# Destination of the elementwise result in the score row-max reduction of a cross-attention plus MoE FFN kernel

A Trainium2 kernel in raw Bass, reviewed for correctness before it was run.

## The reference

~~~python
import numpy as np
import jax
import jax.numpy as jnp
def _softmax(x, axis=-1):
    return jax.nn.softmax(x, axis=axis)
def _gelu(x):
    return jax.nn.gelu(x, approximate=True)
def _silu(x):
    return jax.nn.silu(x)
def _sigmoid(x):
    return jax.nn.sigmoid(x)
def _layernorm(x, axis=-1, eps=1e-05):
    m = jnp.mean(x, axis=axis, keepdims=True)
    v = jnp.var(x, axis=axis, keepdims=True)
    return (x - m) / jnp.sqrt(v + eps)
def _scatter_add(tgt, idx, src, axis=0):
    return tgt.at[idx].add(src)
def _segment_sum(src, seg, n):
    return jax.ops.segment_sum(src, seg, n)
kernel_name = 'mk_xattn_ffn_d1_seqx_r4_c583c4'
def setup_inputs(seed: int=0):
    np.random.seed(seed)
    _w = jnp.asarray
    def _rec_inputs():
        import jax
        import jax.numpy as jnp
        _rk = jax.random.key(seed)
        x = -0.0002928 + 1 * jax.random.normal(jax.random.fold_in(_rk, 1), (2, 512, 256), jnp.float32)
        _lenS = 512 - jax.random.randint(jax.random.fold_in(_rk, 7), (2,), 0, max(1, 512 // 4) + 1, jnp.int32)
        _lenS2 = 1024 - jax.random.randint(jax.random.fold_in(_rk, 8), (2,), 0, max(1, 1024 // 4) + 1, jnp.int32)
        _ctx_1024P = jax.random.normal(jax.random.fold_in(_rk, 11), (2, 16, 256), jnp.float32)
        _ctx_1024c = jax.random.dirichlet(jax.random.fold_in(_rk, 511), 0.3 * jnp.ones((16,), jnp.float32), (2, 1024))
        _ctx_1024t = jnp.einsum('bsk,bkd->bsd', _ctx_1024c, _ctx_1024P)
        _ctx_1024t = _ctx_1024t * jax.lax.rsqrt(jnp.mean(jnp.square(_ctx_1024t)) + 1e-12) * 0.953939
        ctx_1024 = -1.39393e-06 + 0.999914 * (_ctx_1024t + 0.3 * jax.random.normal(jax.random.fold_in(_rk, 611), (2, 1024, 256), jnp.float32))
        return (x, ctx_1024)
    x, ctx_1024 = _rec_inputs()
    def _L0_xattn_setup():
        import jax, jax.numpy as jnp
        import numpy as np
        B, S, D, H = (2, 512, 256, 16)
        HD = D // H
        SCALE = HD ** (-0.5)
        NEG = -1000000000.0
        key = jax.random.key(seed)
        ks = jax.random.split(key, 7)
        w_std = 1.0 / np.sqrt(D)
        return {'query': jax.random.normal(ks[0], (B, S, D), dtype=jnp.float32), 'key': jax.random.normal(ks[1], (B, S, D), dtype=jnp.float32), 'value': jax.random.normal(ks[2], (B, S, D), dtype=jnp.float32), 'Wq': jax.random.normal(ks[3], (D, D), dtype=jnp.float32) * w_std, 'Wk': jax.random.normal(ks[4], (D, D), dtype=jnp.float32) * w_std, 'Wv': jax.random.normal(ks[5], (D, D), dtype=jnp.float32) * w_std, 'Wo': jax.random.normal(ks[6], (D, D), dtype=jnp.float32) * w_std}
    _L0_xattn_all = _L0_xattn_setup()
    _L0_xattn_in = {k: v for k, v in _L0_xattn_all.items() if k in ('Wq', 'Wk', 'Wv', 'Wo')}
    del _L0_xattn_all
    def _L0_ffn_setup():
        import jax, jax.numpy as jnp
        import numpy as np
        H = 256
        I = 1024
        E = 4
        LN_EPS = 1e-12
        def _layer_norm(x, gamma, beta, eps=LN_EPS):
            mu = jnp.mean(x, axis=-1, keepdims=True)
            var = jnp.mean(jnp.square(x - mu), axis=-1, keepdims=True)
            return (x - mu) * jax.lax.rsqrt(var + eps) * gamma + beta
        key = jax.random.key(seed)
        ks = jax.random.split(key, 8)
        B, S = (4, 128)
        scale = 0.02
        return {'hidden_states': jax.random.normal(ks[0], (B, S, H), jnp.float32), 'W_router': jax.random.normal(ks[1], (H, E), jnp.float32) * scale, 'W1': jax.random.normal(ks[2], (E, H, I), jnp.float32) * scale, 'b1': jax.random.normal(ks[3], (E, I), jnp.float32) * scale, 'Wo': jax.random.normal(ks[4], (I, H), jnp.float32) * scale, 'bo': jax.random.normal(ks[5], (H,), jnp.float32) * scale, 'ln_gamma': jnp.ones((H,), jnp.float32), 'ln_beta': jnp.zeros((H,), jnp.float32)}
    _L0_ffn_all = _L0_ffn_setup()
    _L0_ffn_in = {k: v for k, v in _L0_ffn_all.items() if k in ('W_router', 'W1', 'b1', 'Wo', 'bo', 'ln_gamma', 'ln_beta')}
    del _L0_ffn_all
    return {'x': x, 'ctx_1024': ctx_1024, 'L0_xattn_Wq': _L0_xattn_in['Wq'], 'L0_xattn_Wk': _L0_xattn_in['Wk'], 'L0_xattn_Wv': _L0_xattn_in['Wv'], 'L0_xattn_Wo': _L0_xattn_in['Wo'], 'L0_ffn_W_router': _L0_ffn_in['W_router'], 'L0_ffn_W1': _L0_ffn_in['W1'], 'L0_ffn_b1': _L0_ffn_in['b1'], 'L0_ffn_Wo': _L0_ffn_in['Wo'], 'L0_ffn_bo': _L0_ffn_in['bo'], 'L0_ffn_ln_gamma': _L0_ffn_in['ln_gamma'], 'L0_ffn_ln_beta': _L0_ffn_in['ln_beta']}
def reference(x, ctx_1024, L0_xattn_Wq, L0_xattn_Wk, L0_xattn_Wv, L0_xattn_Wo, L0_ffn_W_router, L0_ffn_W1, L0_ffn_b1, L0_ffn_Wo, L0_ffn_bo, L0_ffn_ln_gamma, L0_ffn_ln_beta):
    import jax
    import jax.numpy as jnp
    def _L0_xattn_ref(query, key, value, Wq, Wk, Wv, Wo):
        import jax, jax.numpy as jnp
        import numpy as np
        B, S, D, H = (2, 512, 256, 16)
        HD = D // H
        SCALE = HD ** (-0.5)
        NEG = -1000000000.0
        b, sq, d = query.shape
        sk = key.shape[1]
        q = (query @ Wq.T).reshape(b, sq, H, HD).transpose(0, 2, 1, 3)
        k = (key @ Wk.T).reshape(b, sk, H, HD).transpose(0, 2, 1, 3)
        v = (value @ Wv.T).reshape(b, sk, H, HD).transpose(0, 2, 1, 3)
        scores = jnp.einsum('bhqd,bhkd->bhqk', q, k) * SCALE
        causal = jnp.arange(sq)[:, None] >= jnp.arange(sk)[None, :]
        scores = jnp.where(causal[None, None], scores, NEG)
        attn = jax.nn.softmax(scores, axis=-1)
        out = jnp.einsum('bhqk,bhkd->bhqd', attn, v)
        out = out.transpose(0, 2, 1, 3).reshape(b, sq, d)
        return out @ Wo.T
    def _L0_ffn_ref(hidden_states, W_router, W1, b1, Wo, bo, ln_gamma, ln_beta):
        import jax, jax.numpy as jnp
        import numpy as np
        H = 256
        I = 1024
        E = 4
        LN_EPS = 1e-12
        def _layer_norm(x, gamma, beta, eps=LN_EPS):
            mu = jnp.mean(x, axis=-1, keepdims=True)
            var = jnp.mean(jnp.square(x - mu), axis=-1, keepdims=True)
            return (x - mu) * jax.lax.rsqrt(var + eps) * gamma + beta
        B, S, _ = hidden_states.shape
        x = hidden_states.reshape(-1, H)
        logits = x @ W_router
        expert_idx = jnp.argmax(logits, axis=-1)
        h = jnp.einsum('th,ehi->tei', x, W1) + b1
        h = jax.nn.gelu(h, approximate=False)
        onehot = jax.nn.one_hot(expert_idx, E, dtype=x.dtype)
        intermediate = jnp.einsum('te,tei->ti', onehot, h)
        y = intermediate @ Wo + bo + x
        y = _layer_norm(y, ln_gamma, ln_beta)
        return y.reshape(B, S, H)
    x = x + _L0_xattn_ref(_layernorm(x, axis=-1), ctx_1024, ctx_1024, L0_xattn_Wq, L0_xattn_Wk, L0_xattn_Wv, L0_xattn_Wo)
    x = x + _L0_ffn_ref(_layernorm(x, axis=-1), L0_ffn_W_router, L0_ffn_W1, L0_ffn_b1, L0_ffn_Wo, L0_ffn_bo, L0_ffn_ln_gamma, L0_ffn_ln_beta)
    return x
_drawn_inputs = setup_inputs
def setup_inputs(seed=0):
    import zlib
    import numpy as np
    out = dict(_drawn_inputs(seed))
    spreads = {'L0_ffn_ln_gamma': (1.0, 0.2), 'L0_ffn_ln_beta': (0.0, 0.1)}
    factors = {'L0_ffn_b1': 8.0, 'L0_ffn_bo': 5.794}
    for name, (base, spread) in spreads.items():
        noise = np.random.default_rng([zlib.crc32(name.encode()), seed]).standard_normal(out[name].shape)
        drawn = base * np.exp(spread * noise) if base else spread * noise
        out[name] = jnp.asarray(drawn.astype(out[name].dtype))
    for name, factor in factors.items():
        out[name] = (out[name] * factor).astype(out[name].dtype)
    return out
~~~

## The kernel before

This version failed with a data race:

~~~text
RaceCondition: Single-core race (core 0)
WRITE(junk_74) without proper synchronization with prior op WRITE(junk_74) which is DVE instruction #46, but this WRITE is only synchronized with DVE instructions through #44.
Prior Instruction I-887 : DVE TENSOR_TENSOR_REDUCE_ADD_MAX wait:S[s_fill]>=1 out=[dt.bfloat16@junk_74_set:[[512, 128], [1, 512]], dt.float32@mmax_81_set+12:[[32, 128], [1, 1]]] in=[dt.float32@ps_set:[[4096, 128], [1, 512]], dt.bfloat16@mask_75_set:[[512, 128], [1, 512]], -1000000000000000000000000000000, 1] isa_opcode=174 verify=True op_name=TENSOR_TENSOR_REDUCE_ADD_MAX rd1_en=True subdim=0 shape=CustomDveShape.TTSS imm2=0.0 row=1 perf_max=0 stateful=False 
Current Instruction I-889 : DVE TENSOR_TENSOR_REDUCE_ADD_MAX wait:S[s_fill]>=2 out=[dt.bfloat16@junk_74_set:[[512, 128], [1, 384]], dt.float32@mmax_81_set+8:[[32, 128], [1, 1]]] in=[dt.float32@ps_set+512:[[4096, 128], [1, 384]], dt.bfloat16@mask_75_set+128:[[512, 128], [1, 384]], -1000000000000000000000000000000, 1] isa_opcode=174 verify=True op_name=TENSOR_TENSOR_REDUCE_ADD_MAX rd1_en=True subdim=0 shape=CustomDveShape.TTSS imm2=0.0 row=1 perf_max=0 stateful=False 
~~~

~~~python
import concourse.bass as bass
from concourse import mybir
from contextlib import ExitStack
def cross_attention_moe_ffn(nc: bass.Bass, x, ctxT, wqT, wkT, wvT, woT, w_router, w1, b1, wo, bo, gamma, beta, out):
    fp32, bf16, f32r = mybir.dt.float32, mybir.dt.bfloat16, mybir.dt.float32r
    ALU, ACT = mybir.AluOpType, mybir.ActivationFunctionType
    P = 128
    B, SQ, D = x.shape
    HD = 16
    H = D // HD
    SCALE = HD ** -0.5
    KC = D // P
    QT = SQ // P
    NT = B * QT
    HU = P // HD
    NU = B * KC
    GH = 4
    NG = B * H // GH
    GB = NG // B
    NH = B * H
    E, _, I = w1.shape
    IC = I // P
    LN_EPS, FFN_EPS = 1e-5, 1e-12
    PARTS_Q = (0, 0, 0, 1, 1, 2)
    PARTS_K = (0, 1, 2, 0, 1, 0)
    KROWS = HD * len(PARTS_Q)
    KROWS_M = KROWS + 2
    PCOLS = P * QT * (QT + 1) // 2
    NEG = -1.0e30
    LAG = 8
    AUG = 3
    PR = 8
    ctx = ExitStack()
    with ctx:
        SBUF_BASE = 16512
        place = {"next": SBUF_BASE}
        def width(shape, dt):
            n = mybir.dt.size(dt)
            for d in shape[1:]:
                n *= d
            return -(-n // 32) * 32
        def sb(name, shape, dt=fp32):
            at = place["next"]
            place["next"] = at + width(shape, dt)
            place[name] = at
            return nc.alloc_sbuf_tensor_at(name, shape, dt, offset=at)
        def over(name, shape, dt, first, skip=0):
            return nc.alloc_sbuf_tensor_at(name, shape, dt, offset=place[first] + skip)
        def sem(name):
            return ctx.enter_context(nc.semaphore(name))
        xs = sb("xs", [P, NT, D])
        xn = sb("xn", [P, NT, D])
        xnT = sb("xnT", [P, KC, B * SQ])
        ctxT_s = sb("ctxT_s", [P, KC, B, SQ])
        w1f = over("w1f", [P, 2, E, KC, P], fp32, "ctxT_s")
        wqkv = sb("wqkv", [P, 3, KC, D])
        g_ring = over("g_ring", [P, 2, SQ], fp32, "wqkv")
        wo_att = sb("wo_att", [P, GB, D])
        vaug = sb("vaug", [P, NT, H, 32])
        aug = sb("aug", [P, AUG, 2, HU, SQ], bf16)
        pT = sb("pT", [P, PR, PCOLS])
        split = sb("split", [P, 2, 3, SQ], bf16)
        rest = sb("rest", [P, 2, SQ])
        oT = sb("oT", [P, 2, SQ])
        rec = over("rec", [P, SQ], fp32, "wqkv", 4 * KC * 2 * D)
        onT = sb("onT", [P, GB, SQ])
        w1h = sb("w1h", [P, 2, E, KC, P], f32r)
        w1l = sb("w1l", [P, 2, E, KC, P], f32r)
        wo_s = sb("wo_s", [P, IC, D])
        wr_s = sb("wr_s", [P, KC, E])
        b1f = sb("b1f", [36, I])
        b1s = over("b1s", [36, I], f32r, "rest")
        gam = sb("gam", [P, D])
        bet = sb("bet", [P, D])
        bo_s = sb("bo_s", [P, D])
        junk = sb("junk", [P, SQ], bf16)
        mask = sb("mask", [P, SQ], bf16)
        ident = sb("ident", [P, P])
        identb = sb("identb", [P, P], bf16)
        ones_sq = sb("ones_sq", [P, P])
        sel = sb("sel", [P, P])
        mhalf = sb("mhalf", [P, QT])
        mmax = sb("mmax", [P, 2, QT, GH])
        mparts = sb("mparts", [P, 2, QT, 2, GH], bf16)
        mrow = sb("mrow", [2 * GH, 2, SQ], bf16)
        stats = sb("stats", [P, 3, NT, 6])
        mv = sb("mv", [P, 3, NT, 2])
        veps = sb("veps", [P, 3, NT])
        rstd = sb("rstd", [P, 3, NT])
        lg = sb("lg", [P, NT, E])
        lmax = sb("lmax", [P, NT])
        pri = sb("pri", [P, E])
        oh = sb("oh", [P, NT, 36])
        ohT = over("ohT", [36, B * SQ], f32r, "split")
        XB = E * KC * SQ * 4
        xmT = [[over(f"xmT{half}{part}", [P, E, KC, SQ], f32r, first, part * XB) for part in range(2)]
               for half, first in enumerate(("aug", "pT"))]
        xm_s = over("xm_s", [P, 2, E * D], fp32, "aug", 2 * XB)
        ps = ctx.enter_context(nc.psum_tensor("ps", [P, 8, 512], fp32))
        S0, T0, PO, PM = 0, 3, 6, 7
        ld_x = [sem(f"ld_x{b}") for b in range(B)]
        ld_ctx = [sem(f"ld_ctx{b}") for b in range(B)]
        ld_wq, ld_wk, ld_wv = sem("ld_wq"), sem("ld_wk"), sem("ld_wv")
        ld_small = sem("ld_small")
        ld_b1 = sem("ld_b1")
        ld_woT = sem("ld_woT")
        ld_wo = sem("ld_wo")
        ld_w1 = [sem("ld_w1a"), sem("ld_w1b")]
        zeroed = sem("zeroed")
        vzero = sem("vzero")
        stat_done = sem("stat_done")
        veps_done = sem("veps_done")
        rstd_done = sem("rstd_done")
        xn_done = sem("xn_done")
        pre_fill = sem("pre_fill")
        pre_act = sem("pre_act")
        pre_dve = sem("pre_dve")
        mid_done = sem("mid_done")
        low_done = sem("low_done")
        scr_done = [sem("scr_done0"), sem("scr_done1")]
        aug_done = [sem(f"aug_done{s}") for s in range(AUG)]
        s_fill = sem("s_fill")
        s_free = sem("s_free")
        m_done = sem("m_done")
        mh_done = sem("mh_done")
        mdma_done = [sem("mdma_done0"), sem("mdma_done1")]
        t_fill = sem("t_fill")
        t_free = sem("t_free")
        p_masked = sem("p_masked")
        pv_done = sem("pv_done")
        o_done = sem("o_done")
        pm_fill = sem("pm_fill")
        pm_free = sem("pm_free")
        on_done = sem("on_done")
        post_fill = sem("post_fill")
        post_act = sem("post_act")
        post_dve = sem("post_dve")
        oh_step = sem("oh_step")
        xm_done = sem("xm_done")
        b1_done = sem("b1_done")
        w1h_done = sem("w1h_done")
        w1l_done = sem("w1l_done")
        h_fill = sem("h_fill")
        g_done = sem("g_done")
        y_done = sem("y_done")
        xb_done = sem("xb_done")
        fin = sem("fin")
        z_done = sem("z_done")
        out_done = sem("out_done")
        scr = nc.dram_tensor("parts_scratch", (2 * NU, P, 3, SQ), bf16, kind="Internal").ap()
        PRE = []
        for b in range(B):
            PRE += [("xT", b * QT + t) for t in range(QT)]
            PRE += [("qk", 2 * (b * KC + c) + j) for c in range(KC) for j in range(2)]
            PRE += [("v", b * QT + t) for t in range(QT)]
        NPRE = len(PRE)
        def dve_jobs(i):
            return sum(k == "qk" for k, _ in PRE[:i])
        OPEN_JOBS = {GH - 1: [("mT", 0)], LAG - 1: [("mT", 1)]}
        STEPS = NH + 3
        STEP_JOBS = {}
        for n in range(STEPS):
            jobs = []
            g = (n + GH) // GH
            if n % GH == 0 and LAG // GH <= g < NG:
                jobs.append(("mT", g))
            if n % GH == 2 and n >= GH + 2:
                jobs.append(("R", (n - 6) // GH))
            if 0 <= n - (GB * GH + 3) < QT:
                jobs.insert(0, ("x1", n - (GB * GH + 3)))
            STEP_JOBS[n] = jobs
        PMJOBS = OPEN_JOBS[GH - 1] + OPEN_JOBS[LAG - 1] + [j for n in range(STEPS) for j in STEP_JOBS[n]]
        PM_AT = {j: i for i, j in enumerate(PMJOBS)}
        POST = [("x1", t) for t in range(QT, NT)]
        for b in range(B):
            POST += [("xT", b * QT + t) for t in range(QT)] + [("logits", b), ("ohT", b)]
            for t in range(b * QT, (b + 1) * QT):
                POST += [("xmA", t), ("xmB", t)]
        POST_AT = {j: i for i, j in enumerate(POST)}
        def post_act_before(i):
            return sum(k in ("xT", "ohT", "xmA", "xmB") for k, _ in POST[:i])
        def post_dve_before(i):
            return sum(k in ("x1", "logits", "xmA", "xmB") for k, _ in POST[:i])
        def ybank(t):
            return ps[:, 3 + t // 2, t % 2 * D:(t % 2 + 1) * D]
        T_COL = {0: 0, 1: 512, 3: 896, 2: 1024}
        T_LEN = {kt: (QT - kt) * P for kt in range(QT)}
        S_COL = {3: 0, 2: 512, 0: 896, 1: 1024}
        S_LEN = {qt: (qt + 1) * P for qt in range(QT)}
        block = ctx.enter_context(nc.Block())
        @block.sync
        def _(sp):
            for b in range(B):
                sp.dma_start(xs[:, b * QT:(b + 1) * QT, :],
                             x[b].rearrange("(t p) d -> p t d", p=P)).then_inc(ld_x[b], 16)
                if b == 0:
                    sp.dma_start(wqkv[:, 0, :, :], wqT.rearrange("(k p) n -> p k n", p=P)).then_inc(ld_wq, 16)
                sp.dma_start(ctxT_s[:, :, b, :], ctxT[b, :, 0:SQ].rearrange("(k p) s -> p k s", p=P)
                             ).then_inc(ld_ctx[b], 16)
                if b == 0:
                    sp.dma_start(wqkv[:, 1, :, :], wkT.rearrange("(k p) n -> p k n", p=P)).then_inc(ld_wk, 16)
                    sp.dma_start(wqkv[:, 2, :, :], wvT.rearrange("(k p) n -> p k n", p=P)).then_inc(ld_wv, 16)
            def stack(u):
                for j in range(2):
                    s = 2 * u + j
                    sp.wait_ge(low_done, s + 1)
                    sp.dma_start(scr[s], split[:, s % 2, :, :]).then_inc(scr_done[s % 2], 16)
                    if u >= AUG and j == 0:
                        sp.wait_ge(t_fill, 2 * HU * (u - AUG + 1))
                    sp.wait_ge(scr_done[s % 2], 16 * (s // 2 + 1))
                    for r, part in enumerate(PARTS_K if j else PARTS_Q):
                        sp.dma_start(aug[r * HD:(r + 1) * HD, u % AUG, j, :, :],
                                     scr[s, :, part, :].rearrange("(h d) t -> d h t", d=HD)
                                     ).then_inc(aug_done[u % AUG], 16)
            def maxima(g):
                u, h0 = g * GH // HU, g * GH % HU
                sp.wait_ge(pm_free, PM_AT[("mT", g)] + 1)
                for part in range(2):
                    sp.dma_start(aug[KROWS + part:KROWS + part + 1, u % AUG, 0, h0:h0 + GH, :],
                                 mrow[part * GH:(part + 1) * GH, g % 2, :]).then_inc(mdma_done[g % 2], 16)
            def load_w1(c):
                if c >= 2:
                    sp.wait_ge(w1l_done, c - 1)
                for e in range(E):
                    sp.dma_start(w1f[:, c % 2, e, :, :], w1[e, :, c * P:(c + 1) * P].rearrange(
                        "(k p) i -> p k i", p=P)).then_inc(ld_w1[c % 2], 16)
            for u in range(AUG):
                stack(u)
                if u == 1:
                    sp.wait_ge(zeroed, 5)
                    for r in range(GH):
                        sp.dma_start(wo_att[32 * r:32 * r + HD, :, :], woT.rearrange(
                            "(g r d) n -> r d g n", r=GH, d=HD)[r]).then_inc(ld_woT, 16)
                    sp.dma_start(wo_s[:], wo.rearrange("(c p) n -> p c n", p=P)).then_inc(ld_wo, 16)
            maxima(0)
            maxima(1)
            sp.wait_ge(pre_act, NPRE)
            load_w1(0)
            load_w1(1)
            maxima(2)
            stack(AUG)
            for g in range(3, NG):
                maxima(g)
            for c in range(2, IC):
                load_w1(c)
            for t in range(NT):
                b = t // QT
                sp.wait_ge(z_done, t + 1)
                sp.dma_start(out[b, (t % QT) * P:(t % QT + 1) * P, :], xn[:, t, :]).then_inc(out_done, 16)
            sp.wait_ge(out_done, 16 * NT)
        @block.gpsimd
        def _(pool):
            nc.gpsimd.memset(ones_sq[:], 1.0).then_inc(veps_done, 1)
            nc.gpsimd.memset(mask[:], 0.0).then_inc(veps_done, 1)
            nc.gpsimd.memset(mhalf[:], -0.5).then_inc(veps_done, 1)
            nc.gpsimd.memset(wo_att[:], 0.0).then_inc(zeroed, 1)
            for e in range(E):
                nc.gpsimd.memset(pri[:, e:e + 1], float(E - e)).then_inc(veps_done, 1)
            pool.wait_ge(veps_done, 7)
            nc.gpsimd.affine_select(out=ident[:], in_=ones_sq[:], compare_op=ALU.is_equal, fill=0.0, base=0,
                                    pattern=[[-1, P]], channel_multiplier=1).then_inc(zeroed, 1)
            nc.gpsimd.affine_select(out=identb[:], in_=ones_sq[:], compare_op=ALU.is_equal, fill=0.0, base=0,
                                    pattern=[[-1, P]], channel_multiplier=1).then_inc(zeroed, 1)
            nc.gpsimd.affine_select(out=mask[:, SQ - P:SQ], in_=mask[:, SQ - P:SQ], compare_op=ALU.is_ge, fill=NEG,
                                    base=0, pattern=[[-1, P]], channel_multiplier=1).then_inc(zeroed, 1)
            nc.gpsimd.affine_select(out=sel[:].rearrange("p (j r) -> p j r", r=32),
                                    in_=ones_sq[:].rearrange("p (j r) -> p j r", r=32),
                                    compare_op=ALU.is_equal, fill=0.0, base=-HD,
                                    pattern=[[-32, GH], [0, 32]], channel_multiplier=1).then_inc(zeroed, 1)
            own = 7
            pool.wait_ge(zeroed, 5)
            pool.dma_start(wr_s[:], w_router.rearrange("(k p) e -> p k e", p=P)).then_inc(ld_small, 16)
            pool.dma_start(gam[:], gamma[None, :].to_broadcast([P, D])).then_inc(ld_small, 16)
            pool.dma_start(bet[:], beta[None, :].to_broadcast([P, D])).then_inc(ld_small, 16)
            pool.dma_start(bo_s[:], bo[None, :].to_broadcast([P, D])).then_inc(ld_small, 16)
            pool.wait_ge(vzero, 4)
            pool.dma_start(b1f[0:E, :], b1).then_inc(ld_b1, 16)
            pool.dma_start(b1f[32:32 + E, :], b1).then_inc(ld_b1, 16)
            def row_scale(which, b, eps, ready):
                nonlocal own
                t = slice(b * QT, (b + 1) * QT)
                pool.wait_ge(stat_done, ready)
                nc.gpsimd.tensor_scalar(veps[:, which, t], mv[:, which, t, 1], eps, None, ALU.add).then_inc(veps_done, 1)
                own += 1
                pool.wait_ge(veps_done, own)
                nc.gpsimd.tensor_tensor(rstd[:, which, t], veps[:, which, t], mhalf[:, 0:QT], ALU.pow
                                        ).then_inc(rstd_done, 1)
            for b in range(B):
                row_scale(0, b, LN_EPS, b + 1)
            for b in range(B):
                for c in range(KC):
                    for j in range(2):
                        s = 2 * (b * KC + c) + j
                        pool.wait_ge(mid_done, s + 1)
                        nc.gpsimd.tensor_tensor(split[:, s % 2, 2, :], rest[:, s % 2, :], split[:, s % 2, 1, :],
                                                ALU.subtract).then_inc(low_done, 1)
            for n in range(NH):
                pool.wait_ge(t_free, 2 * n + 2)
                pt = pT[:, n % PR, :]
                three = pt.rearrange("p (a b) -> p a b", b=2 * P)[:, 0:5:2, 0:P]
                nc.gpsimd.affine_select(out=three, in_=three, compare_op=ALU.is_ge, fill=0.0, base=0,
                                        pattern=[[0, 3], [1, P]], channel_multiplier=-1)
                one = pt[:, T_COL[3]:T_COL[3] + P]
                nc.gpsimd.affine_select(out=one, in_=one, compare_op=ALU.is_ge, fill=0.0, base=0,
                                        pattern=[[1, P]], channel_multiplier=-1).then_inc(p_masked, 1)
                if n == GB * GH + 3 + QT:
                    row_scale(1, 0, LN_EPS, B + 1)
            row_scale(1, 1, LN_EPS, B + 2)
            for c in range(IC):
                pool.wait_ge(w1h_done, c + 1)
                nc.gpsimd.tensor_tensor(w1l[:, c % 2], w1f[:, c % 2], w1h[:, c % 2].bitcast(fp32),
                                        ALU.subtract).then_inc(w1l_done, 1)
                if c == 1:
                    pool.wait_ge(ld_small, 16 * 4)
                    for b in range(B):
                        t = slice(b * QT, (b + 1) * QT)
                        pool.wait_ge(xm_done, (b + 1) * QT)
                        nc.gpsimd.tensor_tensor(xn[:, t, :], xn[:, t, :], bo_s[:].rearrange(
                            "p (o d) -> p o d", o=1).to_broadcast([P, QT, D]), ALU.add).then_inc(xb_done, 1)
                        nc.gpsimd.tensor_tensor(xs[:, t, :], xs[:, t, :], bet[:].rearrange(
                            "p (o d) -> p o d", o=1).to_broadcast([P, QT, D]), ALU.add).then_inc(xb_done, 1)
            for b in range(B):
                row_scale(2, b, FFN_EPS, 2 * B + b + 1)
        @block.scalar
        def _(act):
            for i, (kind, k) in enumerate(PRE):
                act.wait_ge(pre_fill, i + 1)
                bank = ps[:, i % 8, :]
                if kind == "xT":
                    nc.scalar.copy(xnT[:, :, k * P:(k + 1) * P], bank[:, 0:KC * P].rearrange(
                        "p (c t) -> p c t", c=KC)).then_inc(pre_act, 1)
                elif kind == "qk":
                    if k >= 2:
                        act.wait_ge(scr_done[k % 2], 16 * (k // 2))
                    nc.scalar.activation(split[:, k % 2, 0, :], bank, ACT.Copy,
                                         scale=1.0 if k % 2 else SCALE).then_inc(pre_act, 1)
                else:
                    act.wait_ge(vzero, 4)
                    nc.scalar.copy(vaug[:, k, :, 0:HD], bank[:, 0:D].rearrange("p (h d) -> p h d", d=HD)
                                   ).then_inc(pre_act, 1)
            def take_o(g):
                act.wait_ge(pv_done, g + 1)
                if g >= 2:
                    act.wait_ge(on_done, g - 1)
                nc.scalar.copy(oT[:, g % 2, :], ps[:, PO, :]).then_inc(o_done, 1)
            for n in range(NH):
                if n >= PR:
                    act.wait_ge(pv_done, n // GH - 1)
                act.wait_ge(t_fill, 2 * n + 1)
                nc.scalar.activation(pT[:, n % PR, 0:512], ps[:, T0, :], ACT.Exp).then_inc(t_free, 1)
                act.wait_ge(t_fill, 2 * n + 2)
                nc.scalar.activation(pT[:, n % PR, 512:PCOLS], ps[:, T0 + 1:T0 + 3, :].rearrange(
                    "p a b -> p (a b)")[:, 0:PCOLS - 512], ACT.Exp).then_inc(t_free, 1)
                if n % GH == 1 and n >= GH + 1:
                    take_o((n - 5) // GH)
            take_o(NG - 1)
            def cut_w1(c):
                act.wait_ge(ld_w1[c % 2], 16 * E * (c // 2 + 1))
                if c >= 2:
                    act.wait_ge(h_fill, 2 * (c - 1))
                nc.scalar.copy(w1h[:, c % 2], w1f[:, c % 2]).then_inc(w1h_done, 1)
            for c in range(2):
                cut_w1(c)
            for i, (kind, t) in enumerate(POST):
                if kind not in ("xT", "ohT", "xmA", "xmB"):
                    continue
                act.wait_ge(post_fill, i + 1)
                bank = ps[:, i % 8, :]
                if kind == "xT":
                    nc.scalar.copy(xnT[:, :, t * P:(t + 1) * P], bank[:, 0:KC * P].rearrange(
                        "p (c t) -> p c t", c=KC)).then_inc(post_act, 1)
                elif kind == "ohT":
                    nc.scalar.copy(ohT[:, t * SQ:(t + 1) * SQ], bank[0:36, :]).then_inc(post_act, 1)
                else:
                    e0 = 0 if kind == "xmA" else 2
                    half, c0 = t // QT, (t % QT) * P
                    nc.scalar.copy(xmT[half][0][:, e0:e0 + 2, :, c0:c0 + P], bank.rearrange(
                        "p (e k t) -> p e k t", e=2, k=KC)).then_inc(post_act, 1)
            for c in range(IC):
                for half in range(2):
                    i = 2 * c + half
                    act.wait_ge(h_fill, i + 1)
                    if i >= 2:
                        act.wait_ge(y_done, i - 1)
                    nc.scalar.activation(g_ring[:, i % 2, :], ps[:, i % 3, :], ACT.Gelu).then_inc(g_done, 1)
                if 2 <= c + 2 < IC:
                    cut_w1(c + 2)
        @block.vector
        def _(dve):
            nc.vector.memset(vaug[:], 0.0).then_inc(fin, 1)
            dve.wait_ge(fin, 1)
            nc.vector.memset(vaug[:, :, :, HD:HD + 1], 1.0).then_inc(vzero, 1)
            nc.vector.memset(oh[:], 0.0).then_inc(vzero, 1)
            nc.vector.memset(aug[KROWS:KROWS_M, :, 1, :, :], 1.0).then_inc(vzero, 1)
            nc.vector.memset(b1f[:], 0.0).then_inc(vzero, 1)
            own = 1
            def row_stats(which, src, b):
                nonlocal own
                for t in range(b * QT, (b + 1) * QT):
                    nc.vector.bn_stats(stats[:, which, t, :], src(t)).then_inc(fin, 1)
                own += QT
                dve.wait_ge(fin, own)
                for t in range(b * QT, (b + 1) * QT):
                    last = nc.vector.bn_aggr(mv[:, which, t, :], stats[:, which, t, :])
                last.then_inc(stat_done, 1)
            def normalise(which, src, dst, t, signal):
                nc.vector.tensor_scalar(dst, src, mv[:, which, t, 0:1], rstd[:, which, t:t + 1],
                                        ALU.subtract, ALU.mult).then_inc(signal, 1)
            for b in range(B):
                dve.wait_ge(ld_x[b], 16)
                row_stats(0, lambda t: xs[:, t, :], b)
                dve.wait_ge(rstd_done, b + 1)
                for t in range(b * QT, (b + 1) * QT):
                    normalise(0, xs[:, t, :], xn[:, t, :], t, xn_done)
            for i, (kind, k) in enumerate(PRE):
                if kind != "qk":
                    continue
                dve.wait_ge(pre_act, i + 1)
                if k >= 2:
                    dve.wait_ge(low_done, k - 1)
                nc.vector.scalar_tensor_tensor(out=rest[:, k % 2, :], in0=ps[:, i % 8, :],
                                               scalar=1.0 if k % 2 else SCALE, in1=split[:, k % 2, 0, :],
                                               op0=ALU.mult, op1=ALU.subtract).then_inc(pre_dve, 1)
                dve.wait_ge(pre_dve, dve_jobs(i) + 1)
                nc.vector.tensor_copy(split[:, k % 2, 1, :], rest[:, k % 2, :]).then_inc(mid_done, 1)
            dve.wait_ge(zeroed, 5)
            def head_max(n):
                g, j = n // GH, n % GH
                for k, tiles in enumerate(((3,), (2, 0), (1,))):
                    dve.wait_ge(s_fill, 3 * n + k + 1)
                    for qt in tiles:
                        c = S_COL[qt]
                        last = nc.vector.tensor_tensor_reduce(
                            out=junk[:, 0:S_LEN[qt]], in0=ps[:, S0 + c // 512, c % 512:c % 512 + S_LEN[qt]],
                            in1=mask[:, SQ - S_LEN[qt]:SQ], scale=1.0, scalar=NEG, op0=ALU.add, op1=ALU.max,
                            accum_out=mmax[:, g % 2, qt, j:j + 1])
                    last.then_inc(s_free, 1)
                if j == GH - 1:
                    if g >= 2:
                        dve.wait_ge(pm_fill, PM_AT[("mT", g - 2)] + 1)
                    dve.wait_ge(s_free, 3 * n + 3)
                    nc.vector.tensor_scalar(mparts[:, g % 2, :, 0, :], mmax[:, g % 2, :, :], -1.0, None,
                                            ALU.mult).then_inc(mh_done, 1)
                    dve.wait_ge(mh_done, g + 1)
                    nc.vector.scalar_tensor_tensor(out=mparts[:, g % 2, :, 1, :], in0=mmax[:, g % 2, :, :],
                                                   scalar=-1.0, in1=mparts[:, g % 2, :, 0, :],
                                                   op0=ALU.mult, op1=ALU.subtract).then_inc(m_done, 1)
            def pm_job(kind, g):
                at = PM_AT[(kind, g)]
                dve.wait_ge(pm_fill, at + 1)
                if kind == "mT":
                    if g >= 2:
                        dve.wait_ge(mdma_done[g % 2], 32 * (g // 2))
                    nc.vector.tensor_copy(mrow[:, g % 2, :], ps[0:2 * GH, PM, 0:SQ // 2].bitcast(bf16)
                                          ).then_inc(pm_free, 1)
                elif kind == "R":
                    nc.vector.reciprocal(rec[:], ps[:, PM, :]).then_inc(pm_free, 1)
                    dve.wait_ge(pm_free, at + 1)
                    nc.vector.tensor_tensor(onT[:, g % GB, :], oT[:, g % 2, :], rec[:], ALU.mult
                                            ).then_inc(on_done, 1)
                else:
                    nc.vector.tensor_tensor(xs[:, g, :], xs[:, g, :], ps[:, PM, 0:D], ALU.add).then_inc(pm_free, 1)
                    if g == QT - 1:
                        dve.wait_ge(pm_free, at + 1)
                        second_norm(0)
            def second_norm(b):
                row_stats(1, lambda t: xs[:, t, :], b)
                dve.wait_ge(rstd_done, B + b + 1)
                for t in range(b * QT, (b + 1) * QT):
                    normalise(1, xs[:, t, :], xn[:, t, :], t, xn_done)
            for n in range(LAG):
                head_max(n)
                for job in OPEN_JOBS.get(n, []):
                    pm_job(*job)
            for n in range(STEPS):
                if n + LAG < NH:
                    head_max(n + LAG)
                for job in STEP_JOBS[n]:
                    pm_job(*job)
            dve.wait_ge(ld_b1, 32)
            nc.vector.tensor_copy(b1s[:], b1f[:]).then_inc(fin, 1)
            own += 1
            dve.wait_ge(fin, own)
            nc.vector.tensor_tensor(b1s[32:36, :], b1f[32:36, :], b1s[32:36, :].bitcast(fp32), ALU.subtract
                                    ).then_inc(b1_done, 1)
            for i, (kind, t) in enumerate(POST):
                bank = ps[:, i % 8, :]
                if kind == "x1":
                    dve.wait_ge(post_fill, i + 1)
                    nc.vector.tensor_tensor(xs[:, t, :], xs[:, t, :], bank[:, 0:D], ALU.add).then_inc(post_dve, 1)
                    if t % QT == QT - 1:
                        b = t // QT
                        dve.wait_ge(post_dve, post_dve_before(i) + 1)
                        second_norm(b)
                elif kind == "logits":
                    b = t
                    ts = slice(b * QT, (b + 1) * QT)
                    dve.wait_ge(post_fill, i + 1)
                    nc.vector.tensor_copy(lg[:, ts, :], bank[:, 0:QT * E].rearrange("p (t e) -> p t e", e=E)
                                          ).then_inc(post_dve, 1)
                    dve.wait_ge(post_dve, post_dve_before(i) + 1)
                    step = 5 * b
                    nc.vector.tensor_reduce(lmax[:, ts], lg[:, ts, :], mybir.AxisListType.X, ALU.max
                                            ).then_inc(oh_step, 1)
                    dve.wait_ge(oh_step, step + 1)
                    nc.vector.tensor_tensor(lg[:, ts, :], lg[:, ts, :], lmax[:, ts].rearrange(
                        "p (t o) -> p t o", o=1).to_broadcast([P, QT, E]), ALU.is_equal).then_inc(oh_step, 1)
                    dve.wait_ge(oh_step, step + 2)
                    nc.vector.tensor_tensor(lg[:, ts, :], lg[:, ts, :], pri[:].rearrange(
                        "p (o e) -> p o e", o=1).to_broadcast([P, QT, E]), ALU.mult).then_inc(oh_step, 1)
                    dve.wait_ge(oh_step, step + 3)
                    nc.vector.tensor_reduce(lmax[:, ts], lg[:, ts, :], mybir.AxisListType.X, ALU.max
                                            ).then_inc(oh_step, 1)
                    dve.wait_ge(oh_step, step + 4)
                    for c0 in (0, 32):
                        last = nc.vector.tensor_tensor(oh[:, ts, c0:c0 + E], lg[:, ts, :], lmax[:, ts].rearrange(
                            "p (t o) -> p t o", o=1).to_broadcast([P, QT, E]), ALU.is_equal)
                    last.then_inc(oh_step, 1)
                    dve.wait_ge(oh_step, step + 5)
                elif kind == "xmA":
                    if t >= 2:
                        dve.wait_ge(post_fill, POST_AT[("xmB", t - 2)] + 1)
                    for e in range(E):
                        last = nc.vector.tensor_scalar(xm_s[:, t % 2, e * D:(e + 1) * D], xn[:, t, :],
                                                       oh[:, t, e:e + 1], None, ALU.mult)
                    last.then_inc(xm_done, 1)
                if kind in ("xmA", "xmB"):
                    e0 = 0 if kind == "xmA" else 2
                    half, c0 = t // QT, (t % QT) * P
                    dve.wait_ge(post_act, post_act_before(i) + 1)
                    nc.vector.tensor_tensor(xmT[half][1][:, e0:e0 + 2, :, c0:c0 + P],
                                            bank.rearrange("p (e k t) -> p e k t", e=2, k=KC),
                                            xmT[half][0][:, e0:e0 + 2, :, c0:c0 + P].bitcast(fp32),
                                            ALU.subtract).then_inc(post_dve, 1)
            dve.wait_ge(ld_small, 16 * 4)
            for b in range(B):
                dve.wait_ge(y_done, 2 * (IC - 1) + b + 1)
                dve.wait_ge(xb_done, 2 * b + 2)
                for t in range(b * QT, (b + 1) * QT):
                    nc.vector.tensor_tensor(xn[:, t, :], ybank(t), xn[:, t, :], ALU.add).then_inc(fin, 1)
                own += QT
                dve.wait_ge(fin, own)
                row_stats(2, lambda t: xn[:, t, :], b)
                dve.wait_ge(rstd_done, 2 * B + b + 1)
                for t in range(b * QT, (b + 1) * QT):
                    normalise(2, xn[:, t, :], xn[:, t, :], t, fin)
                own += QT
                dve.wait_ge(fin, own)
                for t in range(b * QT, (b + 1) * QT):
                    nc.vector.tensor_tensor(xn[:, t, :], xn[:, t, :], gam[:], ALU.mult).then_inc(fin, 1)
                own += QT
                dve.wait_ge(fin, own)
                for t in range(b * QT, (b + 1) * QT):
                    nc.vector.tensor_tensor(xn[:, t, :], xn[:, t, :], xs[:, t, :], ALU.add).then_inc(z_done, 1)
        @block.tensor
        def _(pe):
            pe.wait_ge(zeroed, 5)
            for i, (kind, k) in enumerate(PRE):
                b = i // (NPRE // B)
                if i >= 8:
                    if PRE[i - 8][0] == "qk":
                        pe.wait_ge(pre_dve, dve_jobs(i - 8) + 1)
                    else:
                        pe.wait_ge(pre_act, i - 7)
                bank = ps[:, i % 8, :]
                if kind == "xT":
                    pe.wait_ge(xn_done, k + 1)
                    for c in range(KC):
                        last = nc.tensor.transpose(bank[:, c * P:(c + 1) * P], xn[:, k, c * P:(c + 1) * P], ident[:])
                elif kind == "qk":
                    u, j = k // 2, k % 2
                    if j == 0:
                        pe.wait_ge(ld_wq, 16)
                        pe.wait_ge(pre_act, b * (NPRE // B) + QT)
                    else:
                        pe.wait_ge(ld_wk, 16)
                        pe.wait_ge(ld_ctx[b], 16)
                    for c in range(KC):
                        src = ctxT_s[:, c, b, :] if j else xnT[:, c, b * SQ:(b + 1) * SQ]
                        last = nc.tensor.matmul(bank, wqkv[:, j, c, u % KC * P:(u % KC + 1) * P], src,
                                                start=(c == 0), stop=(c == KC - 1))
                else:
                    pe.wait_ge(ld_wv, 16)
                    for c in range(KC):
                        last = nc.tensor.matmul(bank[:, 0:D], ctxT_s[:, c, b, k % QT * P:(k % QT + 1) * P],
                                                wqkv[:, 2, c, :], start=(c == 0), stop=(c == KC - 1))
                last.then_inc(pre_fill, 1)
            pe.wait_ge(pre_act, NPRE)
            pe.wait_ge(pre_dve, 2 * NU)
            pe.wait_ge(vzero, 4)
            def scores(n):
                u, h = n // HU, n % HU
                if h == 0:
                    pe.wait_ge(aug_done[u % AUG], 16 * 2 * len(PARTS_Q) * (u // AUG + 1))
                for k, tiles in enumerate(((3,), (2, 0), (1,))):
                    if n >= 1:
                        pe.wait_ge(s_free, 3 * (n - 1) + k + 1)
                    for qt in tiles:
                        c = S_COL[qt]
                        last = nc.tensor.matmul(ps[:, S0 + c // 512, c % 512:c % 512 + S_LEN[qt]],
                                                aug[0:KROWS, u % AUG, 0, h, qt * P:(qt + 1) * P],
                                                aug[0:KROWS, u % AUG, 1, h, 0:S_LEN[qt]], start=True, stop=True)
                    last.then_inc(s_fill, 1)
            def scores_T(n):
                u, h = n // HU, n % HU
                if n % GH == 0:
                    g = n // GH
                    pe.wait_ge(mdma_done[g % 2], 32 * (g // 2 + 1))
                for k, tiles in enumerate(((0,), (1, 3), (2,))):
                    if n >= 1 and k < 2:
                        pe.wait_ge(t_free, 2 * (n - 1) + k + 1)
                    for kt in tiles:
                        c = T_COL[kt]
                        last = nc.tensor.matmul(ps[:, T0 + c // 512, c % 512:c % 512 + T_LEN[kt]],
                                                aug[0:KROWS_M, u % AUG, 1, h, kt * P:(kt + 1) * P],
                                                aug[0:KROWS_M, u % AUG, 0, h, kt * P:SQ], start=True, stop=True)
                    if k != 1:
                        last.then_inc(t_fill, 1)
            def weigh(g):
                pe.wait_ge(p_masked, GH * (g + 1))
                if g >= 1:
                    pe.wait_ge(o_done, g)
                b = g // GB
                for kt in range(QT):
                    for j in range(GH):
                        n = g * GH + j
                        last = nc.tensor.matmul(ps[32 * j:32 * j + 32, PO, kt * P:SQ],
                                                vaug[:, b * QT + kt, n % H, :],
                                                pT[:, n % PR, T_COL[kt]:T_COL[kt] + T_LEN[kt]],
                                                start=(kt == 0), stop=(kt == QT - 1), skip_group_check=True)
                last.then_inc(pv_done, 1)
            def times_wo(dst, t):
                for g in range(GB):
                    last = nc.tensor.matmul(dst, onT[:, g, t % QT * P:(t % QT + 1) * P], wo_att[:, g, :],
                                            start=(g == 0), stop=(g == GB - 1))
                return last
            def pm_job(kind, g):
                at = PM_AT[(kind, g)]
                if at >= 1:
                    pe.wait_ge(pm_free, at)
                if kind == "mT":
                    pe.wait_ge(m_done, g + 1)
                    for qt in range(QT):
                        last = nc.tensor.transpose(ps[0:2 * GH, PM, qt * P // 2:(qt + 1) * P // 2].bitcast(bf16),
                                                   mparts[:, g % 2, qt, :, :].rearrange("p a b -> p (a b)"),
                                                   identb[:])
                elif kind == "R":
                    pe.wait_ge(o_done, g + 1)
                    last = nc.tensor.matmul(ps[:, PM, :], sel[:], oT[:, g % 2, :], start=True, stop=True)
                else:
                    if g == 0:
                        pe.wait_ge(ld_woT, 16 * GH)
                        pe.wait_ge(on_done, GB)
                    last = times_wo(ps[:, PM, 0:D], g)
                last.then_inc(pm_fill, 1)
            for n in range(LAG):
                scores(n)
                for job in OPEN_JOBS.get(n, []):
                    pm_job(*job)
            for n in range(STEPS):
                if n + LAG < NH:
                    scores(n + LAG)
                if n < NH:
                    scores_T(n)
                if n % GH == 1 and n >= GH + 1:
                    weigh((n - GH - 1) // GH)
                for job in STEP_JOBS[n]:
                    pm_job(*job)
            pe.wait_ge(s_free, 3 * NH)
            pe.wait_ge(t_free, 2 * NH)
            pe.wait_ge(pm_free, len(PMJOBS))
            for i, (kind, t) in enumerate(POST):
                if i >= 8:
                    if POST[i - 8][0] in ("xT", "ohT"):
                        pe.wait_ge(post_act, post_act_before(i - 8) + 1)
                    else:
                        pe.wait_ge(post_dve, post_dve_before(i - 8) + 1)
                bank = ps[:, i % 8, :]
                if kind == "x1":
                    pe.wait_ge(on_done, NG)
                    last = times_wo(bank[:, 0:D], t)
                elif kind == "xT":
                    pe.wait_ge(xn_done, NT + t + 1)
                    for c in range(KC):
                        last = nc.tensor.transpose(bank[:, c * P:(c + 1) * P], xn[:, t, c * P:(c + 1) * P], ident[:])
                elif kind == "logits":
                    pe.wait_ge(ld_small, 16 * 4)
                    pe.wait_ge(post_act, post_act_before(POST_AT[("xT", t * QT + QT - 1)]) + 1)
                    for j in range(QT):
                        for c in range(KC):
                            tt = t * QT + j
                            last = nc.tensor.matmul(bank[:, j * E:(j + 1) * E], xnT[:, c, tt * P:(tt + 1) * P],
                                                    wr_s[:, c, :], start=(c == 0), stop=(c == KC - 1))
                elif kind == "ohT":
                    pe.wait_ge(oh_step, 5 * (t + 1))
                    for j in range(QT):
                        last = nc.tensor.transpose(bank[0:36, j * P:(j + 1) * P], oh[:, t * QT + j, :], ident[:])
                else:
                    if kind == "xmA":
                        pe.wait_ge(xm_done, t + 1)
                    e0 = 0 if kind == "xmA" else 2
                    for j in range(2 * KC):
                        c0 = e0 * D + j * P
                        last = nc.tensor.transpose(bank[:, j * P:(j + 1) * P], xm_s[:, t % 2, c0:c0 + P], ident[:])
                last.then_inc(post_fill, 1)
            pe.wait_ge(post_act, post_act_before(len(POST)))
            pe.wait_ge(post_dve, post_dve_before(len(POST)))
            pe.wait_ge(b1_done, 1)
            pe.wait_ge(ld_wo, 16)
            def hidden(i):
                c, half = i // 2, i % 2
                if half == 0:
                    pe.wait_ge(w1l_done, c + 1)
                if i >= 3:
                    pe.wait_ge(g_done, i - 2)
                bank = ps[:, i % 3, :]
                nc.tensor.matmul(bank, b1s[:, c * P:(c + 1) * P], ohT[:, half * SQ:(half + 1) * SQ],
                                 start=True, stop=False)
                for e in range(E):
                    for k in range(KC):
                        for w, part in ((w1h, 0), (w1l, 0), (w1h, 1)):
                            last = nc.tensor.matmul(bank, w[:, c % 2, e, k, :], xmT[half][part][:, e, k, :],
                                                    start=False, stop=(w is w1h and part == 1 and e == E - 1
                                                                       and k == KC - 1))
                last.then_inc(h_fill, 1)
            def share(i):
                c, half = i // 2, i % 2
                pe.wait_ge(g_done, i + 1)
                for j in range(QT):
                    last = nc.tensor.matmul(ybank(half * QT + j), g_ring[:, i % 2, j * P:(j + 1) * P],
                                            wo_s[:, c, :], start=(c == 0 and j % 2 == 0), stop=(c == IC - 1),
                                            skip_group_check=True)
                last.then_inc(y_done, 1)
            hidden(0)
            for i in range(1, 2 * IC):
                hidden(i)
                share(i - 1)
            share(2 * IC - 1)
def kernel(x, ctx_1024, L0_xattn_Wq, L0_xattn_Wk, L0_xattn_Wv, L0_xattn_Wo, L0_ffn_W_router, L0_ffn_W1, L0_ffn_b1,
           L0_ffn_Wo, L0_ffn_bo, L0_ffn_ln_gamma, L0_ffn_ln_beta):
    import numpy as np
    import concourse.bacc as bacc
    from concourse import mybir
    from concourse.bass_utils import run_bass_kernel_spmd
    laid = {
        "x": x, "ctxT": np.transpose(ctx_1024, (0, 2, 1)),
        "wqT": np.transpose(L0_xattn_Wq), "wkT": np.transpose(L0_xattn_Wk), "wvT": np.transpose(L0_xattn_Wv),
        "woT": np.transpose(L0_xattn_Wo), "w_router": L0_ffn_W_router, "w1": L0_ffn_W1, "b1": L0_ffn_b1,
        "wo": L0_ffn_Wo, "bo": L0_ffn_bo, "gamma": L0_ffn_ln_gamma, "beta": L0_ffn_ln_beta,
    }
    nc = bacc.Bacc("TRN2", target_bir_lowering=False, num_devices=1)
    arrays, aps = {}, []
    for name, a in laid.items():
        a = np.ascontiguousarray(a)
        arrays[f"in_{name}"] = a
        aps.append(nc.dram_tensor(f"in_{name}", a.shape, mybir.dt.from_np(a.dtype), kind="ExternalInput").ap())
    out = nc.dram_tensor("out_x", arrays["in_x"].shape, mybir.dt.float32, kind="ExternalOutput").ap()
    cross_attention_moe_ffn(nc, *aps, out)
    r = run_bass_kernel_spmd(nc, [arrays], core_ids=[0])
    return r.results[0]["out_x"]
~~~

## The change

For each head, the Vector engine adds the causal mask to the score tiles in PSUM and keeps only the row maximum in `mmax`. The full-width sum is a by-product that nothing uses. This version writes that by-product back over the score tile it came from and drops the shared SBUF tile `junk`. Successive reductions therefore no longer share a destination, and no extra wait on the Vector engine is needed.

~~~diff
--- before.py
+++ after.py
@@ -72,9 +72,8 @@
         b1s = over("b1s", [36, I], f32r, "rest")
         gam = sb("gam", [P, D])
         bet = sb("bet", [P, D])
         bo_s = sb("bo_s", [P, D])
-        junk = sb("junk", [P, SQ], bf16)
         mask = sb("mask", [P, SQ], bf16)
         ident = sb("ident", [P, P])
         identb = sb("identb", [P, P], bf16)
         ones_sq = sb("ones_sq", [P, P])
@@ -429,10 +428,11 @@
                 for k, tiles in enumerate(((3,), (2, 0), (1,))):
                     dve.wait_ge(s_fill, 3 * n + k + 1)
                     for qt in tiles:
                         c = S_COL[qt]
+                        scores = ps[:, S0 + c // 512, c % 512:c % 512 + S_LEN[qt]]
                         last = nc.vector.tensor_tensor_reduce(
-                            out=junk[:, 0:S_LEN[qt]], in0=ps[:, S0 + c // 512, c % 512:c % 512 + S_LEN[qt]],
+                            out=scores, in0=scores,
                             in1=mask[:, SQ - S_LEN[qt]:SQ], scale=1.0, scalar=NEG, op0=ALU.add, op1=ALU.max,
                             accum_out=mmax[:, g % 2, qt, j:j + 1])
                     last.then_inc(s_free, 1)
                 if j == GH - 1:
~~~

## The check

The check is the build for the chip, then a run in the instruction-level simulator with its race detector on. The run must end, and the outputs must be finite and agree with the reference within bounds. The ways it can end:

A. it passes
B. a data race: two accesses to the same memory (SBUF, PSUM or DRAM) that nothing orders, a PSUM bank conflict among them
C. a semaphore race: a wait that different increments can meet, or an increment or clear that is not ordered with a wait and can change what the wait sees
D. deadlock or hang: instructions wait on each other for ever, whether the build finds the cycle, the simulator stops, or the run times out
E. NaN or inf turns up in an output or on the way
F. wrong values: finite, but they differ from the reference by more than the check allows
G. a read of memory that was never written or still holds another tile's data, or an access out of bounds
H. the build refuses the kernel: no space, an operand or instruction that the hardware rules do not allow, or a check of the builder such as low-precision accumulation
I. the chip stops the program with an error

## The review, before the run

**The reported race.** Every reduction used to write `junk[:, 0:S_LEN[qt]]`, so two back-to-back DVE writes overlapped with no wait that orders them. The output is now `scores`, the same view as `in0`. From `S_COL = {3: 0, 2: 512, 0: 896, 1: 1024}`, qt 3 covers bank 0. qt 2 covers bank 1 columns 0–383, qt 0 covers bank 1 columns 384–511, and qt 1 covers bank 2 columns 0–255. Within a head no two outputs overlap. The `accum_out` cells differ in `qt` or `j`.

**The same tile one head later.** DVE writes bank k and raises `s_free`. PE waits `s_free >= 3 * (n - 1) + k + 1` before refilling that bank and raises `s_fill`. DVE waits `s_fill >= 3 * n + k + 1`. The DVE-to-DVE write order closes through PE, and so does PE's write over DVE's. The groups `(3,), (2, 0), (1,)` match banks 0, 1 and 2, so PE and DVE never share one of these banks.

**Destroying the scores.** Nothing reads them afterwards. `scores_T` recomputes the products from `aug` into banks 3–5. The next score matmul has `start=True`, so engine-written data there does not matter. POST waits `s_free >= 3 * NH`.

**Legality.** The output goes from bf16 in SBUF to fp32 in PSUM. The Trainium skill's PSUM page allows 4-byte VectorE writes there and at most one PSUM tensor input; `mask` is in SBUF. Masked values are about -1e30, which is finite. Removing `junk` only frees space.

**Code after the old stopping point.**
- `mmax`: the `s_free >= 3n+3` wait precedes the read. Reuse at g+2 follows `pm_fill` of mT(g).
- `mparts`, `mrow`: guarded by `pm_fill` of mT(g-2) and by `mdma_done` at 32 per use.
- `aug` slot 0 for u=3: `t_fill >= 16` means heads 0–7 are finished.
- `pT` slots: `pv_done >= n // GH - 1` covers the group of head n-8.
- Banks 3–5: two `t_free` per head against `2(n-1)+k+1`. Bank 6 uses `pv_done`/`o_done`. Bank 7 has one job list for PE and DVE.
- `onT`: x1(3) comes before R(4) at step 22, so batch 0 is read before it is overwritten.
- Aliases: `w1f` after `pre_act >= NPRE`; `b1s`, `ohT`, `xmT` and `xm_s` after the chain through PE.
- FFN: `g_done >= i - 2` for three banks, `y_done >= i - 1` for two `g_ring` slots, `h_fill >= 2(c-1)` for `w1h`.
- Two output tiles share a bank; only the even one has `start`, so the odd one finds cleared bits.

**Deadlock.** The tight spot is DVE step 22: `second_norm(0)` waits for `rstd_done` 3, which Pool gives after head 23. PE needs `scores(31)` first, hence head_max(30), which DVE did before its step-22 jobs. x1(3) raises `pm_free` before the norm, so PE can issue R(4) and reach `scores_T(23)`. It closes. `weigh` runs at steps 5…33 and R at 6…34, eight each.

**Semaphores.** Sharing DMAs are waited for in full: 192 per `aug_done` use, 64 for `ld_small`, 64 for `ld_woT`, 64 per `ld_w1` use.

**Numerics.** Six bf16 part products with a two-part maximum give near-fp32 scores. The tie break through `pri` picks the first expert. The W1 and x operands keep high and low parts.

**Least trust.** `rec` at R(6) and R(7). R(5)'s multiply reads `rec`, and R(6)'s `reciprocal` overwrites it with no wait on `on_done` for R(5). For earlier groups a `head_max` group with its `s_free` wait falls in between; after step 23 none does. This is a write after a read on one in-order engine. The earlier write of `rec` is covered by `pm_free >= at + 1`. It should be safe unless the detector demands a wait for that case. The rest of the doubt is that the earlier run stopped at head 0, so later phases are closed only by reading.

A 0.74, B 0.11, C 0.02, D 0.03, E 0.01, F 0.05, G 0.01, H 0.02, I 0.01

Forecast: A.

## The result

The version failed with a data race.

~~~text
RaceCondition: Single-core race (core 0)
WRITE(rec_63) without proper synchronization with prior op READ(rec_63) which is DVE instruction #353, but this WRITE is only synchronized with DVE instructions through #352.
Prior Instruction I-1215 : DVE TensorTensor wait:S[pm_free]>=18 out=[dt.float32@onT_64_set+512:[[2048, 128], [1, 512]]] in=[dt.float32@oT_62_set+512:[[1024, 128], [1, 512]], dt.float32@rec_63_set:[[512, 128], [1, 512]]] op=AluOpType.mult  update:S[on_done]++1
Current Instruction I-1217 : DVE Reciprocal wait:S[pm_fill]>=19 out=[dt.float32@rec_63_set:[[512, 128], [1, 512]]] in=[dt.float32@ps_set+3584:[[4096, 128], [1, 512]]]  update:S[pm_free]++1
~~~

## The repair

A later version passed the same check. Against the failing version:

~~~diff
--- before.py
+++ after.py
@@ -454,6 +454,8 @@
                     nc.vector.tensor_copy(mrow[:, g % 2, :], ps[0:2 * GH, PM, 0:SQ // 2].bitcast(bf16)
                                           ).then_inc(pm_free, 1)
                 elif kind == "R":
+                    if g >= 1:
+                        dve.wait_ge(on_done, g)
                     nc.vector.reciprocal(rec[:], ps[:, PM, :]).then_inc(pm_free, 1)
                     dve.wait_ge(pm_free, at + 1)
                     nc.vector.tensor_tensor(onT[:, g % GB, :], oT[:, g % 2, :], rec[:], ALU.mult
~~~

## Why

**What collided.** The report names two Vector instructions on `rec`. The prior one is a multiply that waits `S[pm_free]>=18`, reads `rec` and writes `onT_64_set+512`. The current one is a `Reciprocal` that waits `S[pm_fill]>=19` and writes `rec`. In `pm_job` these are `nc.vector.tensor_tensor(onT[:, g % GB, :], oT[:, g % 2, :], rec[:], ALU.mult)` and the next job's `nc.vector.reciprocal(rec[:], ps[:, PM, :])`.

**Which jobs.** The waits are `at + 1`, so the jobs are indices 17 and 18 of `PMJOBS`. With NG = 8, GB = 4 and STEPS = 35 the list is:
- 0–9: mT0, mT1, mT2, R0, mT3, R1, mT4, R2, mT5, R3
- 10–15: x1(0), x1(1), mT6, x1(2), x1(3), R4
- 16–19: mT7, R5, R6, R7

Index 17 is R(5). The offsets +512 in `onT` and `oT` agree, since 5 % 4 = 1 and 5 % 2 = 1. Index 18 is R(6).

**Why nothing orders them.** R(6)'s reciprocal waits only for `pm_fill` 19. The PE matmul that raises it waits `pe.wait_ge(pm_free, at)`, here 18. `pm_free` 18 is raised by R(5)'s reciprocal, not by the multiply that follows it. This fits the tool's numbers: synchronized through #352, while the multiply is #353.

The other path ends one group short. PE also waits `o_done` 7, which comes from `take_o(6)`. That waits `on_done >= g - 1`, so 5, and `on_done` 5 is R(4)'s multiply. R(5)'s multiply raises 6.

**Why earlier R jobs are covered.** From R(0) to R(5), an mT or x1 job stands between each pair of R jobs. The Vector instruction that raises `pm_free` for that job comes after the previous multiply in the engine's order. PE's wait on `pm_free` therefore carries the multiply along. R(5), R(6) and R(7) are adjacent, so that cover is gone. By the same count R(7) against R(6) is also open; the run stopped before showing it.

**The change under review.** The `rec` lines are the same in the version before, which stopped earlier at `junk`. The in-place `out=scores` did its work: this run shows no complaint about the reductions, and the later version passed with it. The edit neither causes nor cures the `rec` fault.

**The repair.** `if g >= 1:` / `dve.wait_ge(on_done, g)` precedes the reciprocal. Only the multiplies raise `on_done`, once per group, so the value g means that R(g-1)'s multiply has completed and its read of `rec` is over. For R(6) the wait is 6, exactly the missing increment. The wait cannot hang, because that multiply stands earlier in the same Vector program. It adds a true completion order and does not merely hide the pair from the checker. It also closes R(7); for R(1) to R(5) the count says it is redundant. The repair is these two lines only.

**Not settled.** No run shows the version before reaching the `rec` code, or R(7) failing by itself.

## On a chip

Harm on a chip is unlikely but not shown either way: the Vector queue is strict FIFO, and in PE program order the matmuls of steps 27 to 30 lie between R(5)'s and R(6)'s matmuls, so R(5)'s multiply probably has time to finish reading `rec`. The Trainium skill's page "VectorE: DVE Perf Modes" measures same-engine reads after writes as unsafe without a semaphore. For this write after a read nothing shown gives a measurement, and no semaphore guarantees the order.

## The review in hindsight

The review named the exact place, R(6)'s reciprocal overwriting `rec` "with no wait on `on_done` for R(5)", and even saw that R(6) and R(7) differ from the earlier groups. It still chose A and gave B 0.11.

The step that went wrong is: "This is a write after a read on one in-order engine... It should be safe unless the detector demands a wait for that case." Engine order was taken as enough for the check. The report for the version before already argued against that: it rejected two Vector instructions on `junk`, issued in order on the same engine, because the later was "only synchronized with DVE instructions through #44". That pair was a write after a write, but it showed that issue order on one engine did not satisfy the tool.

The arithmetic to finish was short. `pm_free >= 18` reaches R(5)'s reciprocal and `on_done >= 5` reaches R(4)'s multiply, so no wait covers R(5)'s multiply. The sentence "The earlier write of `rec` is covered by `pm_free >= at + 1`" answered for the write of `rec` but left its reader open. The suspicion was stated and never closed by a line of code, which should have turned the forecast to B.

## What to carry to other kernels

When a single buffer is written and then read by two instructions of one engine, check that the next overwrite is ordered behind an increment that covers the reader, not just the writer; this race detector did not accept issue order on one engine, for a write after a write or a write after a read.

Cover that comes through other jobs in a shared list may exist only while those jobs are interleaved. List the order to the end and test the pairs that become adjacent in the tail.

After one race is repaired, expect the next run to reach unchanged code that the first stop had hidden.
